# A change to a kernel

A Trainium2 kernel in raw Bass. Each change is traced through the code before it is run; then its result is given, and at the end why.

## The inputs

The reference program's inputs, by name, type and shape:

~~~text
x: float32 [16, 64, 512]
ctx_4096: float32 [16, 64, 512]
pos_BxS2: int32 [16, 64]
mask_BxSxS2_ik0: int32 [16, 64, 64]
mask_1x1xSxS2_ff0: float32 [1, 1, 64, 64]
g_xattn: float32 [2]
g_ffn: float32 [2]
L0_xattn_Wq: float32 [512, 4096]
L0_xattn_Wk: float32 [512, 1024]
L0_xattn_Wv: float32 [512, 1024]
L0_xattn_Wo: float32 [4096, 512]
L0_ffn_gate_w: float32 [16, 512]
L0_ffn_u: float32 [896, 512]
L0_ffn_g: float32 [896, 512]
L0_ffn_d: float32 [512, 896]
L1_xattn_Wq: float32 [4096, 512]
L1_xattn_Wk: float32 [1024, 512]
L1_xattn_Wv: float32 [1024, 512]
L1_xattn_Wo: float32 [512, 4096]
L1_xattn_q_norm_w: float32 [128]
L1_xattn_k_norm_w: float32 [128]
L1_ffn_A: float32 [4, 16, 512]
L1_ffn_B: float32 [4, 512, 16]
L1_ffn_Wr: float32 [4, 512]
~~~

## The kernel

This version passes the check below. Parts that the changes do not touch are left out, as marked.

~~~python
from contextlib import ExitStack
import concourse.bass as bass
import numpy as np
from concourse import mybir
P = 128
B, S, E = 16, 64, 512
T = B * S
NT = T // P
KC = E // P
H, G, D = 32, 8, 128
J = H // G
GB = 4
# ... lines 13 to 45 left out
def build(nc, x, ctx_t, pos, mask0, mask1, gate_in, wq0, wq1, wk0, wk1, wv0, wv1, wo0, wo1, router_t, up_t, glu_t, down_t,
# ... lines 47 to 60 left out
    with stack:
# ... lines 62 to 156 left out
        ln_signals = {"sd": 2, "rs": 2} | dict.fromkeys(("stats", "moments", "normed", "transposed", "hi", "lo"), NT)
        att = [Stage("att")]
        att.append(Stage("att", att[0], att_signals))
        lns = [Stage("ln")]
# ... lines 161 to 198 left out
        def ln_turn(pe, c, i):
            pe.wait_ge(*c("normed", i + 1))
            if i >= 2:
                pe.wait_ge(*c("lo", i - 1))
# ... lines 203 to 209 left out
        def ln_low(dve, c, i):
            dve.wait_ge(*c("hi", i + 1))
            nc.vector.tensor_tensor(hT_lo[:, :, i * P:(i + 1) * P], ps_h[i % 2].rearrange("p (k t) -> p k t", k=KC),
                                    hT_hi[:, :, i * P:(i + 1) * P].bitcast(F32), ALU.subtract).then_inc(c["lo"], 1)
# ... lines 214 to 558 left out
        def att_wq_high(act, lay, g, j):
            c = att[lay]
            act.wait_ge(*c("wq_in", 16 * (g + 1)))
            if not (isinstance(g, int) and g == 0):
# ... lines 563 to 572 left out
        def first_scores(lay, g, h):
            return lay == 0 and isinstance(g, int) and (g, h) == (0, 1)
        def second_first_scores(lay, g, h):
            return lay == 1 and isinstance(g, int) and (g, h) == (0, 1)
        def last_step(lay, g, h):
            return lay == 1 and isinstance(g, int) and (g, h) == (G - 1, 1)
        def att_mask(eng, lay, u, h):
            c = att[lay]
            if lay == 0:
                if isinstance(u, int) and u == 0:
# ... lines 583 to 671 left out
        def query_bank(lay, h, j):
            return ps_q[(h + 1 + j) % 2 if lay else j % 2]
        def sums_bank(h):
            return ps_q[(h + 1) % 2]
        def att_pe(pe, lay, beside):
            c = att[lay]
            def project(g, h, j):
                u = 2 * g + h
                n = 4 * u + j
                if h == 0:
                    pe.wait_ge(*c("wq_hi", 4 * g + j + 1))
                    pe.wait_ge(*c("wq_lo", 4 * g + j + 1))
                if lay == 0:
                    if not (isinstance(g, int) and n < 2):
                        pe.wait_ge(*c("q_read", n - 1))
                elif j == 1:
                    if not (isinstance(g, int) and u == 0):
                        pe.wait_ge(*c("ssq_t", u))
                elif not (isinstance(g, int) and n == 0):
                    pe.wait_ge(*c("q_rot", n if j == 0 else n - 1))
                bank = query_bank(lay, h, j)
                for k in range(KC):
                    last = three(bank[:, :], wq_hi[:, k, j * D:(j + 1) * D], wq_lo[:, k, j * D:(j + 1) * D],
                                 hT_hi[:, k, h * HALF:(h + 1) * HALF], hT_lo[:, k, h * HALF:(h + 1) * HALF], k == 0, k == KC - 1)
                last.then_inc(c["q_done"], 1)
            def square_sums(u, h):
                pe.wait_ge(*c("q_sq", 4 * u + 4))
                pe.wait_ge(*c("q_rot", 4 * u + 3))
                squares = q_sq.rearrange("p j (t c q) -> p c t j q", t=PAIRS, c=4)
                for k in range(4):
                    last = nc.tensor.matmul(sums_bank(h)[k * QB:(k + 1) * QB, :], ones[:, 0:QB], squares[:, k], start=True, stop=True)
                last.then_inc(c["ssq"], 1)
            def score(u, h, g):
                pe.wait_ge(*c("q_rot", 4 * u + 4))
                pe.wait_ge(*c(f"k_in{h}", 16 * (g + 1)))
                if not (isinstance(u, int) and u == 0):
                    pe.wait_ge(*c("s_turned", u))
                elif lay:
                    pe.wait_ge(*lns[2]("lo", NT))
                for t in range(PAIRS):
                    for par in range(2):
                        b = (2 * t + par) * S
                        last = nc.tensor.matmul(ps_s[par * S:(par + 1) * S, t * JS:(t + 1) * JS], kT[:, h, b:b + S], qT[:, h, :, b:b + S],
                                                start=True, stop=True)
                last.then_inc(c["scored"], 1)
            def values(u, h, g):
                pe.wait_ge(*c("p_hi", u + 1))
                pe.wait_ge(*c("p_lo", u + 1))
                pe.wait_ge(*c("v_in", 32 * (g + 1)))
                if not (isinstance(u, int) and u == 0):
                    pe.wait_ge(*c("y_added", 4 * u))
                elif lay == 0:
                    pe.wait_ge(kv["v_lo"], 2 * NT * NB)
                for half in range(2):
                    for tt in range(2):
                        t = 2 * half + tt
                        cols = slice(t * JS, (t + 1) * JS)
                        for n, (v_part, p_part) in enumerate(((v_hi, p_hi), (v_hi, p_lo), (v_lo, p_hi))):
                            for par in range(2):
                                rows = slice(par * S, (par + 1) * S)
                                last = nc.tensor.matmul(ps_b[2 * half + par][:, tt * JS:(tt + 1) * JS], v_part[rows, h * PAIRS + t, :],
                                                        p_part[rows, cols], start=n == 0, stop=n == 2)
                                if tt == 1 and n == 2:
                                    last.then_inc(c["o_done"], 1)
            def project_out(u, h, g, t):
                if t % 2 == 0:
                    pe.wait_ge(*c("o_hi", 4 * u + t + 2))
                    pe.wait_ge(*c("o_lo", 4 * u + t + 2))
                if t == 0 and h == 0:
                    pe.wait_ge(*c("wo_hi", 4 * g + 4))
                    pe.wait_ge(*c("wo_lo", 4 * g + 4))
                for j in range(J):
                    last = three(ps_b[t][:, :], o_hi[:, t, j, :], o_lo[:, t, j, :], wo_hi[:, j, :], wo_lo[:, j, :], j == 0, j == J - 1)
                last.then_inc(c["y_done"], 1)
            def step(g, h, do_project, do_score, do_finish, next_wq):
                us, up = 2 * g + h - 1, 2 * g + h - 2
                if lay == 0 and isinstance(g, int) and (g, h) == (0, 0):
                    for i in range(3):
                        kv_late_tile(pe, i)
                    for j in range(J):
# ... lines 752 to 767 stand in the diff
                if do_project:
                    if not first_scores(lay, g, h):
                        project(g, h, 1)
                    if at_first:
                        ln_turn(pe, lns[2], PAIRS)
                        ln_turn(pe, lns[2], PAIRS + 1)
                    project(g, h, 2)
                    if at_first:
                        ln_turn(pe, lns[2], PAIRS + 2)
                        ln_turn(pe, lns[2], PAIRS + 3)
                if do_finish:
                    values(up, h, g - 1)
                if do_project:
                    project(g, h, 3)
                for t in range(PAIRS):
                    if second_first_scores(lay, g, h) and t == 1:
                        square_sums(us + 1, 1)
                    if do_finish:
                        project_out(up, h, g - 1, t)
                    if last_step(lay, g, h) and t == 0:
                        square_sums(us + 1, 1)
            if lay == 0:
                pe.wait_ge(*lns[0]("lo", NT))
                pe.wait_ge(kv["k_done1"], NT * NB)
            else:
                pe.wait_ge(*lns[2]("lo", PAIRS))
            att_steps(pe, step)
            last = 2 * G - 1
            score(last, 1, G - 1)
            beside(0, -1)
            for h in range(2):
                values(last - 1 + h, h, G - 1)
                for t in range(PAIRS):
                    project_out(last - 1 + h, h, G - 1, t)
                    for i in LN_BESIDE[t] if h else ():
                        ln_turn(pe, lns[2 * lay + 1], i)
                    beside(h, t)
        def att_act(act, lay, beside):
            c = att[lay]
            def wo_high(g, j):
                act.wait_ge(*c("wo_in", 16 * (g + 1)))
                if not (isinstance(g, int) and g == 0):
                    act.wait_ge(*c("y_done", 8 * g))
                nc.scalar.activation(wo_hi[:, j, :], wo_raw[:, j, :], ACT.Copy).then_inc(c["wo_hi"], 1)
            def queries(u, h, j):
                act.wait_ge(*c("q_done", 4 * u + j + 1))
                if j == 0 and not (isinstance(u, int) and u == 0):
                    act.wait_ge(*c("ssq", u))
                bank = query_bank(lay, h, j)
                nc.scalar.activation(q_sq[:, j, :], bank[:, :], ACT.Square).then_inc(c["q_sq"], 1)
                nc.scalar.activation(qT[:, h, j, :], bank[:, :], ACT.Copy, scale=qk_w[:, 0:1]).then_inc(c["q_rot"], 1)
            def norms(u):
                act.wait_ge(*c("ssq_all", u + 1))
                if not (isinstance(u, int) and u == 0):
                    act.wait_ge(*c("s_scaled", u))
                nc.scalar.activation(r_q[:, :], r_s[:, :], ACT.Ln, bias=eps_rms[:, 0:1]).then_inc(c["r_ln"], 1)
                act.wait_ge(*c("r_ln", u + 1))
                nc.scalar.activation(r_q[:, :], r_q[:, :], ACT.Exp, bias=zero_b[:, 0:1], scale=-0.5).then_inc(c["r_q"], 1)
            def exponentials(u):
                act.wait_ge(*c("s_shifted", u + 1))
                nc.scalar.activation(p_sb[:, :], s_sb[:, :], ACT.Exp, bias=zero_b[:, 0:1],
                                     scale=1.0 if lay else Q_SCALE).then_inc(c["p_exp"], 1)
            def probs_high(u):
                act.wait_ge(*c("p_turned", u + 1))
                if not (isinstance(u, int) and u == 0):
                    act.wait_ge(*c("o_done", 4 * u))
                nc.scalar.activation(p_hi[:, :], pT[:, :], ACT.Copy).then_inc(c["p_hi"], 1)
            def out_high(u, n):
                half, par = divmod(n, 2)
                act.wait_ge(*c("o_done", 4 * u + n + 1))
                nc.scalar.activation(o_hi[:, 2 * half:2 * half + 2, :, par * S:(par + 1) * S],
                                     ps_b[n].rearrange("p (t j q) -> p t j q", t=2, j=J), ACT.Copy).then_inc(c["o_hi"], 1)
            def step(g, h, do_project, do_score, do_finish, next_wq):
                uq, us, up = 2 * g + h, 2 * g + h - 1, 2 * g + h - 2
                if lay == 0 and isinstance(g, int) and (g, h) == (0, 0):
                    kv_values_hi(act, LATE, 0)
                    kv_stage_keys(act, NB - 1, NT - 1)
                    for i in range(1, NT - 1):
                        kv_values_hi(act, LATE, i)
                if first_scores(lay, g, h):
                    kv_values_hi(act, LATE, NT - 1)
                if do_score and lay:
                    norms(us)
                if do_finish and h == 0 and not (isinstance(g, int) and g == 1):
                    for j in range(J):
                        wo_high(g - 1, j)
                for j in range(J):
                    if second_first_scores(lay, g, h):
# ... lines 856 to 859 left out
                    if second_first_scores(lay, g, h) and j == 3:
                        exponentials(us)
                    if do_project and lay:
                        queries(uq, h, j)
                        if isinstance(g, int) and (g, h) == (0, 0) and j in (1, 2):
# ... lines 865 to 868 left out
                if do_score and not second_first_scores(lay, g, h):
# ... lines 870 to 874 left out
                if do_score:
# ... lines 876 to 901 left out
        def att_pool(pool, lay):
# ... lines 903 to 906 left out
            def rotate(u, h, j):
                pool.wait_ge(*c("q_read", 4 * u + j + 1))
                if isinstance(u, int) and (u, j) == (0, 0):
                    pool.wait_ge(kv["k_spilled"], 16 * KEY_SPILLS[4])
                nc.gpsimd.tensor_tensor(qT[:, h, j, :], q_t1[:, j % 2, :], q_t2[:, j % 2, :], ALU.add).then_inc(c["q_rot"], 1)
            def step(g, h, do_project, do_score, do_finish, next_wq):
# ... lines 913 to 916 left out
                def split(wo, wq):
                    for j in wo if do_finish and h == 0 and not (isinstance(g, int) and g == 1) else ():
# ... lines 919 to 930 left out
                if second_first_scores(lay, g, h):
# ... lines 932 to 935 left out
                if lay == 0 and isinstance(g, int) and (g, h) == (1, 0):
# ... lines 937 to 951 left out
                if do_score and lay:
# ... lines 953 to 956 left out
                if do_score:
# ... lines 958 to 960 left out
                if do_score:
                    att_normalise(pool, lay, us)
                split((), (3,))
                if do_score:
# ... lines 965 to 976 left out
        def att_dve(dve, lay, beside):
            c = att[lay]
            def rotate(u, h, j):
                n = 4 * u + j
                dve.wait_ge(*c("q_done", n + 1))
                if not (isinstance(u, int) and n < 2):
# ... lines 983 to 995 left out
            def turn_sums(u, h):
# ... lines 997 to 999 left out
                if not (isinstance(u, int) and u == 0):
# ... lines 1001 to 1033 left out
            def turn_probs(u):
                dve.wait_ge(*c("p_normed", u + 1))
                if lay == 0 and isinstance(u, int) and u == 0:
# ... lines 1037 to 1044 left out
            def add_output(u, h, t):
                n = 4 * u + t
                dve.wait_ge(*c("y_done", n + 1))
                if not (isinstance(u, int) and u == 0):
# ... lines 1049 to 1052 left out
            def step(g, h, do_project, do_score, do_finish, next_wq):
# ... lines 1054 to 1075 left out
                if second_first_scores(lay, g, h):
# ... lines 1077 to 1092 left out
                if lay == 0 and isinstance(g, int) and (g, h) == (0, 0):
# ... lines 1094 to 1099 left out
                if lay or not (isinstance(g, int) and (g, h) == (1, 0)):
                    rotated(0)
                if do_score:
# ... lines 1103 to 1112 left out
                if do_score:
# ... lines 1114 to 1119 left out
                if do_score:
# ... lines 1121 to 1123 left out
                if do_score:
# ... lines 1125 to 1209 left out
        def split_parts(m):
            w, n = splits[m]
            raw, hi, lo = {"r": (r_raw, rT_hi, rT_lo), "g": (g_raw, gT_hi, gT_lo), "u": (u_raw, uT_hi, uT_lo), "d": (d_raw, dT_hi, dT_lo)}[w]
            if w == "r":
                return raw[:, :, :], hi[:, :, :], lo[:, :, :]
            if w == "d":
                return raw[:, n, :], hi[:, n, :], lo[:, n, :]
            own = slice(n * P, (n + 1) * P)
            return raw[:, :, own], hi[:, :, own], lo[:, :, own]
        def split_high(act, m):
# ... lines 1220 to 1228 left out
            raw, hi, lo = split_parts(m)
            nc.scalar.activation(hi, raw, ACT.Copy).then_inc(moe["w_hi"], 1)
        def split_low(eng, m, done):
            eng.wait_ge(moe["w_hi"], m + 1)
            raw, hi, lo = split_parts(m)
            eng.tensor_tensor(lo, raw, hi.bitcast(F32), ALU.subtract).then_inc(moe[done], 1)
# ... lines 1235 to 1243 left out
        def gated_values(i):
            return gu1 if isinstance(i, int) and i == 1 else gu
        def moe_pe(pe):
            c = moe
            def logits(h):
                pe.wait_ge(*lns[1]("lo", (h + 1) * PAIRS))
# ... lines 1250 to 1258 left out
            def up(i, r, half, between=None):
# ... lines 1260 to 1262 left out
                if not (isinstance(i, int) and i == 0):
                    pe.wait_ge(c["gu"], 2 * i + half - 1)
                for bank, hi, lo, name in ((ps_q[half], gT_hi, gT_lo, "g_done"), (ps_b[half], uT_hi, uT_lo, "u_done")):
                    for k in range(KC):
                        last = three(bank[:, 0:FH], f_hi[:, r, k, :], f_lo[:, r, k, :], hi[:, k, half * FH:(half + 1) * FH],
                                     lo[:, k, half * FH:(half + 1) * FH], k == 0, k == KC - 1)
# ... lines 1269 to 1271 left out
            def hidden_t(i):
                pe.wait_ge(c["hid"], 2 * i + 2)
                if not (isinstance(i, int) and i == 0):
# ... lines 1275 to 1278 left out
            def down(i, r, between=None):
                pe.wait_ge(c["hdT_lo"], 2 * i + 2)
                if not (isinstance(i, int) and i < 2):
# ... lines 1282 to 1324 left out
            def last_hidden_t():
                pe.wait_ge(*lns[2]("lo", PAIRS))
# ... lines 1327 to 1332 left out
        def moe_act(act):
# ... lines 1334 to 1337 left out
            def silu(i, half):
                act.wait_ge(c["g_done"], 2 * i + half + 1)
                if not (isinstance(i, int) and i == 0):
                    act.wait_ge(c["gu"], 2 * i + half - 1)
                nc.scalar.activation(sg[:, half, :], ps_q[half][:, 0:FH], ACT.Silu, bias=zero_b[:, 0:1]).then_inc(c["silu"], 1)
            def tokens(i, r):
                if not (isinstance(i, int) and i < 2):
                    act.wait_ge(c["u_done"], 2 * i - 2)
                nc.scalar.activation(f_hi[:, r, :, :], hT_hi[:, :, bass.ts(i, P)].bitcast(F32), ACT.Copy).then_inc(c["f_hi"], 1)
            def hidden_hi(i):
                for b, (n0, n1) in enumerate(((0, 4), (4, FT))):
                    act.wait_ge(c["hid_t"], i + 1)
                    if not (isinstance(i, int) and i == 0):
# ... lines 1351 to 1398 left out
        def moe_pool(pool):
# ... lines 1400 to 1404 left out
            def tokens(i, r):
                if not (isinstance(i, int) and i < 2):
                    pool.wait_ge(c["u_done"], 2 * i - 2)
                nc.gpsimd.tensor_copy(f_lo[:, r, :, :], hT_lo[:, :, bass.ts(i, P)].bitcast(F32)).then_inc(c["f_lo"], 1)
            def weigh(i, half):
                pool.wait_ge(c["gu"], 2 * i + half + 1)
                if not (isinstance(i, int) and i == 0):
# ... lines 1412 to 1420 left out
            pool.wait_ge(*lns[1]("lo", PAIRS))
# ... lines 1422 to 1437 left out
        def moe_dve(dve):
            c = moe
            def gated(i, half):
                dve.wait_ge(c["silu"], 2 * i + half + 1)
                dve.wait_ge(c["u_done"], 2 * i + half + 1)
                if not (isinstance(i, int) and i < 2):
                    before = 0 if isinstance(i, int) and i == 2 else i - 1
# ... lines 1445 to 1540 left out
        def lora_mid(pe, h):
            pe.wait_ge(*lns[3]("lo", (h + 1) * PAIRS))
# ... lines 1543 to 1775 left out
~~~

## The check

Each version is built for the chip and then run in the instruction-level simulator with its race detector on. The run must end, and the outputs must be finite and agree with the reference within bounds. A version can fail by a data race, a semaphore race, a deadlock, NaN or inf, wrong values, a read of memory that it has not written, or a refusal by the build. The simulator fills memory that was never written with NaN and refuses most reads of bytes that still belong to an earlier tile.

## Change 1, to the kernel above

~~~diff
--- before.py
+++ after.py
@@ -752,16 +752,16 @@
                         project(g, h, j)
                         kv_late_tile(pe, 3 + j)
                     return
-                if do_score and lay:
-                    if not (isinstance(g, int) and (g, h) == (1, 0)):
-                        square_sums(us, 1 - h)
-                    score(us, 1 - h, g if h else g - 1)
+                if do_score and lay and not (isinstance(g, int) and (g, h) == (1, 0)):
+                    square_sums(us, 1 - h)
                 at_first = lay and isinstance(g, int) and (g, h) == (0, 0)
                 if do_project:
+                    if second_first_scores(lay, g, h):
+                        pe.wait_ge(*lns[2]("lo", NT))
                     project(g, h, 0)
                 if first_scores(lay, g, h):
                     project(g, h, 1)
-                if do_score and lay == 0:
+                if do_score:
                     score(us, 1 - h, g if h else g - 1)
                 if first_scores(lay, g, h):
                     kv_late_tile(pe, NT - 1)
~~~

### Trace

1. Hunk, in order.
 (a) The layer-1 block at the head of `step` keeps `square_sums(us, 1 - h)` and loses `score(us, 1 - h, ...)`. It touches `ps_q`, `q_sq`, `ssq`.
 (b) Before `project(g, h, 0)`, the step (0, 1) of layer 1 gains `pe.wait_ge(*lns[2]("lo", NT))`. It guards `hT_hi`/`hT_lo`.
 (c) `if do_score and lay == 0` becomes `if do_score`, so layer 1 scores after project 0. It touches `ps_s`, `kT`, `qT`, `scored`.

2. Place (a): does square_sums run for the same units? It is skipped only at (1, 0), where us=1. That unit is served in step (0, 1) at t=1: `square_sums(us + 1, 1)`, us=0, unit 1. Unit 15 comes from `last_step`. Step (0, 1) does unit 0, (1, 1) unit 2, (7, 1) unit 14. Each unit is summed once, as before.

3. PSUM bank of project 0 against the sums. `sums_bank(1-h)` is `ps_q[(2-h)%2]`: bank 1 for h=1, bank 0 for h=0. `query_bank(1, h, 0)` is `ps_q[(h+1)%2]`: bank 0 for h=1, bank 1 for h=0. They differ, so project 0 does not overwrite sums still being read. Project 1 uses the sums bank, and waits `ssq_t` at u, which covers unit u-1. That wait stays.

4. Who last used project 0's bank? At u=3 (g=1, h=1) it is bank 0; unit 2 used bank 0 for j=1 and 3. Project 0 waits `q_rot` 12, so ACT has read all four projections of unit 2. At u=1 the wait is `q_rot` 4. The `score` wait `q_rot` 4(us+1)=4u is the same number, so its removal from in front takes no cover away.

5. Does ACT now overwrite `qT` under a pending score? `queries(u, h, j)` writes `qT[:, h, j, :]`; the delayed `score(us, 1 - h)` reads `qT[:, 1-h]`, the other half. The half h was read by score(u-2), issued in step u-1 before its project 1, hence before project(u, 0). ACT waits `q_done` 4u+1. The Trainium skill's TensorE page says matmuls start and complete in program order, so that increment covers score(u-2).

6. `q_sq` is shared between units. `queries` at j=0 waits `ssq` at u, so the sums of unit u-1 are done. The order is intact whether score comes sooner or later.

7. Place (b): did the old score supply cover for project 0? For u=0 in layer 1, score held `pe.wait_ge(*lns[2]("lo", NT))`, and project(0, 1, 0) reads `hT` columns HALF onward, the tiles of the later turns. The new wait replaces it, on the same engine and semaphore, at value NT=8. The turns PAIRS..PAIRS+3 = 4..7 are issued in step (0, 0), so 8 can be reached. Between square_sums and this wait no instruction was inserted, so the PE blocks at the point where the old score blocked. `score` repeats the wait for `ps_s`, harmlessly.

8. Place (c), deadlock: can project 0 wait for something that needs the score now behind it? Its waits are `q_rot` 4u, from ACT's previous step, and for h=0 `wq_hi` and `wq_lo` at 4g+1. At (1, 0) these are 5, while score(1) now comes later. The splits of wq for g+1 can overwrite j=0 after project(0, 1, 0). The lines placing them are partly left out; the pool's visible `split((), (3,))` follows `att_normalise(pool, lay, us)`, which depends on score(us) of its own step. If that step is (0, 1), us=0 and that score has been issued. Layer 0 already issues project 0 before score with these same split helpers. No visible cycle.

9. Project 1 onward. Score still precedes project 1, with `s_turned` u, `k_in` 16(g+1) unchanged. In (0, 1) ACT runs `exponentials(0)` before queries j=3; score(0) comes before project 1, so `s_shifted` 1 can arrive. `norms(us)` needs `ssq_all`, fed by square_sums, still first.

10. Does ACT block ahead of queries j=0 on a score? `norms(us)` waits `s_scaled` at us, the previous unit; `wo_high` at g≥2 waits `y_done` 8(g-1), from finishes two steps and more back, issued already. No loop closes. `ps_s` keeps its guard `s_turned`, whichever matmul precedes.

11. Counts and coverage: one score per unit as before, (0, 0) presumably without do_score, the tail's `score(last, 1, G - 1)` unchanged. A step with do_project false and do_score true would still score, since (c) is outside `if do_project`.

12. Forecast: the riskiest access is project(0, 1, 0) reading the second half of `hT`, closed by the added `lo` NT wait. The remaining doubt is the hidden placement of the wq splits. A pass is expected.

Verdict before the run: it passes the check (chance of passing: 90 in 100).

### Result

The version passed the check. It also gave the right result on a Trainium2 chip.

## Why change 1 passed

A near version failed with a data race:

~~~text
RaceCondition: Single-core race (core 0)
READ(hT_lo) without proper synchronization with prior op WRITE(hT_lo) which is DVE instruction #903, but this READ is only synchronized with DVE instructions through #902.
Prior Instruction I-7873 : DVE TensorTensor wait:S[ln_hi]>=23 out=[dt.float32r@hT_lo_set+768:[[4096, 128], [1024, 4], [1, 128]]] in=[dt.float32@ps_s_set:[[1024, 128], [1, 512]], dt.float32@hT_hi_set+768:[[4096, 128], [1024, 4], [1, 128]]] op=AluOpType.subtract  update:S[ln_lo]++1
[cut]
~~~

From that version to this one:

~~~diff
--- before.py
+++ after.py
@@ -757,4 +757,6 @@
                 at_first = lay and isinstance(g, int) and (g, h) == (0, 0)
                 if do_project:
+                    if second_first_scores(lay, g, h):
+                        pe.wait_ge(*lns[2]("lo", NT))
                     project(g, h, 0)
                 if first_scores(lay, g, h):
~~~

The easiest place to break is layer 1's step (0, 1), where `project(g, h, 0)` now issues ahead of `score`. That projection reads `hT_lo[:, k, h * HALF:(h + 1) * HALF]`, columns 512 to 1023, tiles 4 to 7, which the DVE writes in `ln_low` for `lns[2]`. Before the change, `score` at us = 0 waited `lns[2]("lo", NT)` first and so covered the projection as well.

The PE's other waits fall short. `ln_turn` waits `lo` only at i - 1, so turn 7 proves six tiles, 0 to 5; project 0's only own wait in this step is `q_rot` at 4 (the `wq_hi` and `wq_lo` waits stand under `if h == 0`), and it is not an `ln` wait.

The near version lacks only the two added lines. Its message shows a read of `hT_lo` against a DVE write at offset 768, which is tile 6, ordered only through the preceding DVE instruction. That fits the gap of tiles 6 and 7. The printed part of the message does not name the reader, but in step (0, 1) only project 0 stands between the added wait and the same wait in `score`, so the added lines can newly cover only that projection's reads.

`pe.wait_ge(*lns[2]("lo", NT))` raises the proof to all eight tiles before the read. The rule, from the code and the message: a read on one engine needs a wait that covers the last write by the other. For the rest, `score` keeps its own waits, and project 0's bank differs from `sums_bank(1 - h)`.

The trace in hindsight. Step 7 decided it: it found that the removed `score` had carried the `lo` wait for project 0, and that the new line replaces it at 8. It did not count what `ln_turn` already proved, tiles 0 to 5.

Step 10 is false in "from finishes two steps and more back": `wo_high(g - 1, j)` waits `y_done` 8(g - 1), whose last unit is 2g - 3, finished in step (g - 1, 1), one step back. Those matmuls are still issued earlier, so the conclusion stands.

Step 8 rested on left-out lines for the wq splits, and step 11 guessed that (0, 0) has no do_score; the pass shows that neither hid a deadlock.

To carry over. When an instruction is moved behind another on the same engine, list the waits it carried and check which of them also covered the instruction that now goes first, counting exactly how far the remaining waits reach.
